# A change to a kernel

A Trainium2 kernel in raw Bass. Each change is traced through the code before it is run; then its result is given, and at the end why.

## The inputs

From the reference program:

~~~python
kernel_name = 'mk_xattn_ffn_d4_seqx_r8_fb5c23'
~~~

The reference program's inputs, by name, type and shape:

~~~text
x: float32 [128, 64, 128]
ctx_1024: float32 [128, 64, 128]
itok_SxS2_0_2016: int32 [64, 64]
mask_BxS2_ff1: float32 [128, 64]
mask_Bx1x1xS2_if1: int32 [128, 1, 1, 64]
L0_xattn_igate_w: float32 [8, 384]
L0_xattn_igate_b: float32 [8]
L0_xattn_fgate_w: float32 [8, 384]
L0_xattn_fgate_b: float32 [8]
L0_xattn_rpe: float32 [2017, 128]
L0_xattn_ln_w: float32 [128]
L0_xattn_ln_b: float32 [128]
L0_ffn_wf: float32 [128, 128]
L0_ffn_uf: float32 [128, 128]
L0_ffn_bf: float32 [128]
L0_ffn_wi: float32 [128, 128]
L0_ffn_ui: float32 [128, 128]
L0_ffn_bi: float32 [128]
L0_ffn_wc: float32 [128, 128]
L0_ffn_uc: float32 [128, 128]
L0_ffn_bc: float32 [128]
L0_ffn_wo: float32 [128, 128]
L0_ffn_uo: float32 [128, 128]
L0_ffn_bo: float32 [128]
L0_ffn_in_c: float32 [128]
L1_xattn_Wq: float32 [128, 16, 64]
L1_xattn_bq: float32 [16, 64]
L1_xattn_Wk: float32 [128, 16, 64]
L1_xattn_bk: float32 [16, 64]
L1_xattn_Wv: float32 [128, 16, 64]
L1_xattn_bv: float32 [16, 64]
L1_xattn_Wo: float32 [16, 64, 128]
L1_xattn_bo: float32 [128]
L1_ffn_Wr: float32 [8, 128]
L1_ffn_We: float32 [8, 128, 128]
L2_xattn_wq: float32 [128, 128]
L2_xattn_wk: float32 [128, 128]
L2_xattn_wv: float32 [128, 128]
L2_xattn_ln_gamma: float32 [128]
L2_xattn_ln_beta: float32 [128]
L2_xattn_dense_w: float32 [128, 128]
L2_xattn_dense_b: float32 [128]
L2_ffn_W_router: float32 [128, 4]
L2_ffn_W1: float32 [4, 128, 512]
L2_ffn_b1: float32 [4, 512]
L2_ffn_Wo: float32 [512, 128]
L2_ffn_bo: float32 [128]
L2_ffn_ln_gamma: float32 [128]
L2_ffn_ln_beta: float32 [128]
L3_xattn_Wq: float32 [128, 128]
L3_xattn_Wk: float32 [128, 128]
L3_xattn_Wv: float32 [128, 128]
L3_xattn_Wo: float32 [128, 128]
L3_ffn_gate_w: float32 [128, 8]
L3_ffn_fc_w: float32 [8, 128, 512]
L3_ffn_proj_w: float32 [8, 512, 128]
~~~

## The kernel

This version passes the check below. Parts that the changes do not touch are left out, as marked.

~~~python
from contextlib import ExitStack
import concourse.bass as bass
from concourse import mybir
F32 = mybir.dt.float32
BF16 = mybir.dt.bfloat16
I32 = mybir.dt.int32
ALU = mybir.AluOpType
ACT = mybir.ActivationFunctionType
AX_X = mybir.AxisListType.X
ds = bass.ds
P = 128
B, S, D = 128, 64, 128
TOK = B * S
NT = TOK // P
NG = NT // 4
GW = 4 * P
LN_EPS = 1e-5
H0, C0 = 8, 16
H1, C1 = 16, 64
HP1 = H1 // 2
# ... lines 21 to 25 left out
def tile_of(t, i):
    return t[:, ds(i, 1), :].rearrange("p a w -> p (a w)")
def tiles_of(t, i, n):
    return t[:, ds(i, n), :]
def skewed(eng, units, front, back):
    front(0, 0, 0)
    with eng.Fori(0, units // 2 - 1) as j:
        front(2 * j + 1, 1, j)
        back(2 * j, 0, j)
        front(2 * j + 2, 0, j + 1)
        back(2 * j + 1, 1, j)
    last = units // 2 - 1
    front(units - 1, 1, last)
    back(units - 2, 0, last)
    back(units - 1, 1, last)
def two_slots(eng, units, body):
    with eng.Fori(0, units // 2) as j:
        body(2 * j, 0, j)
        body(2 * j + 1, 1, j)
def pipelined(eng, units, steps):
    deepest = max(lag for lag, _ in steps)
    full = (deepest + 1) // 2 * 2
    def one_round(n, j=None):
        for lag, step in steps:
            if j is not None:
                step(2 * j + (n - lag), (n - lag) % 2, j + (n - lag) // 2)
            elif 0 <= n - lag < units:
                step(n - lag, (n - lag) % 2, (n - lag) // 2)
    for n in range(full):
        one_round(n)
    with eng.Fori(0, (units - full) // 2) as j:
# ... lines 57 to 62 stand in the diff
    with eng.Fori(0, units // 2 - 1) as j:
        second(2 * j, 0, j)
        first(2 * j + 1, 1, j)
        third(2 * j, 0, j)
        second(2 * j + 1, 1, j)
        first(2 * j + 2, 0, j + 1)
        third(2 * j + 1, 1, j)
    last = units // 2 - 1
    second(units - 2, 0, last)
    first(units - 1, 1, last)
    third(units - 2, 0, last)
    second(units - 1, 1, last)
    third(units - 1, 1, last)
class Chain:
    def __init__(self, eng, sem, base=0):
        self.eng, self.sem, self.base, self.n = eng, sem, base, 0
    def __call__(self, ins):
        self.n += 1
        ins.then_inc(self.sem, 1)
        self.eng.wait_ge(self.sem, self.base + self.n)
def free_at(u):
    return u + 1
def done_at(u, n=2):
    return u + 1 + n
def bcast_mid(ap, n):
    return ap.rearrange("p (a w) -> p a w", a=1).broadcast_to([ap.shape[0], n, ap.shape[1]])
def bcast_in(ap, n):
    return ap.rearrange("p (w a) -> p w a", a=1).broadcast_to([ap.shape[0], ap.shape[1], n])
class Stage:
# ... lines 92 to 101 left out
    def sb(self, name, shape, dt=F32):
        return self.ctx.enter_context(self.nc.sbuf_tensor(f"{self.name}_{name}", shape, dt))
    def ps(self, name, shape, dt=F32):
        return self.ctx.enter_context(self.nc.psum_tensor(f"{self.name}_{name}", shape, dt))
    def sem(self, name):
        self.sems.append(self.nc.alloc_semaphore(name=f"{self.name}_{name}"))
        return self.sems[-1]
class Resident:
    pass
def stage_setup(nc, R, A):
    with Stage(nc, "setup") as st:
        loaded, made, zeroed = st.sem("loaded"), st.sem("made"), st.sem("zeroed")
        with nc.Block() as block:
            @block.sync
            def _(sp):
                sp.dma_start(R.X[:], A["x"].rearrange("(i p) d -> p i d", p=P)).then_inc(loaded, 16)
                sp.wait_ge(loaded, 16)
            @block.vector
            def _(dve):
# ... lines 121 to 125 left out
                for h in range(2):
                    rows = slice(64 * h, 64 * h + 64)
                    for t in (R.same2, R.tri_incl, R.tri_strict):
                        dve.memset(t[rows, 64 * h:64 * h + 64], 1.0).then_inc(zeroed, 1)
                    dve.memset(R.vmask[rows, :, h, :], 1.0).then_inc(zeroed, 1)
# ... lines 131 to 133 left out
            def _(gp):
# ... lines 135 to 143 left out
                for h in range(2):
                    rows = slice(64 * h, 64 * h + 64)
# ... lines 146 to 159 left out
def stage_stats(nc, R, name, src=None, eps=LN_EPS):
    src = R.X if src is None else src
    with Stage(nc, name) as st:
        raw, t0, t1 = R.stats, R.t0, R.t1
        chain, rooted, var_ready = st.sem("chain"), st.sem("rooted"), st.sem("var_ready")
        with nc.Block() as block:
            @block.vector
            def _(dve):
                with dve.Fori(0, NG) as g:
                    for k in range(4):
                        i = g * 4 + k
                        dve.bn_stats(tile_of(raw, i), tile_of(src, i)).then_inc(chain, 1)
                dve.wait_ge(chain, NT)
                m0, v0, m1, v1 = (raw[:, :, c] for c in (1, 2, 4, 5))
                dve.tensor_tensor(R.mean[:], m0, m1, ALU.add).then_inc(chain, 1)
                dve.tensor_tensor(t0[:], m0, m1, ALU.subtract).then_inc(chain, 1)
                dve.tensor_tensor(t1[:], v0, v1, ALU.add).then_inc(chain, 1)
                dve.wait_ge(chain, NT + 3)
                dve.tensor_scalar(R.mean[:], R.mean[:], 0.5, None, ALU.mult).then_inc(chain, 1)
# ... lines 179 to 189 left out
def stage_norm_T(nc, R, name, w=None, E=0, logits=None, ctxT=None, w_ctx=(), bias=None):
    with Stage(nc, name) as st:
        xh = st.sb("xh", [P, 2, 4, P])
        ps = [st.ps(f"ps{k}", [P, GW]) for k in range(2)]
        normed, turned, moved = (st.sem(n) for n in ("normed", "turned", "moved"))
# ... lines 195 to 198 left out
            wload, prod, taken, ready = (st.sem(n) for n in ("wload", "prod", "taken", "ready"))
        if ctxT is not None:
# ... lines 201 to 203 left out
            cload = [st.sem(f"cload{k}") for k in range(2)]
        n_loads = 16 * (1 + (len(w_ctx) + 1 if ctxT is not None else 0))
        with nc.Block() as block:
            if w is not None:
                @block.sync
                def _(sp):
                    sp.dma_start(ws[:], w).then_inc(wload, 16)
                    if ctxT is not None:
# ... lines 212 to 214 left out
                        def body(g, s, j):
                            sp.wait_ge(prod, free_at(g))
                            sp.dma_start(cs[:, s, :], ctxT[:, ds(g * GW, GW)]).then_inc(cload[s], 16)
# ... lines 218 to 312 left out
def stage_hop(nc, R, A):
    NV = S // 2
# ... lines 315 to 317 left out
        rows = st.sb("rows", [P, NV, D])
# ... lines 319 to 325 left out
        rows_in, turned, spread, prod, moved = (st.sem(n) for n in ("rows_in", "turned", "spread", "prod", "moved"))
# ... lines 327 to 334 left out
                def body(r, s, j):
                    sp.wait_ge(moved, r * 4 + 4 + 4)
                    sp.dma_start(R.khop[:, ds(4 * r, 4), :], kh[:, s, :, :]).then_inc(stored[s], 16)
# ... lines 338 to 381 left out
                def body(r, s, j):
                    dve.wait_ge(prod, r * 4 + 4)
                    dve.tensor_copy(qv[:, s, :, :], q3[:, ds(4 * r, 4), :])
                    dve.wait_ge(turned, done_at(r))
                    for k in range(4):
                        sp = dve.tensor_tensor(bd[:, s, k, :, :], bcast_mid(rT[s][:, k * S:k * S + S], H0),
                                               bcast_in(R.bd16[:], S), ALU.mult)
                    sp.then_inc(spread, 1)
# ... lines 390 to 392 left out
        qT = st.sb("qT", [P, 2, P])
# ... lines 394 to 396 left out
        kbd = st.sb("kbd", [P, 2, 2, H0, S])
        vbd = st.sb("vbd", [P, 2, 2, D])
        dg = st.sb("dg", [P, 2, 512])
        arg = st.sb("arg", [P, 2, 512])
        dec = st.sb("dec", [P, 2, 512])
        cc = st.sb("cc", [P, 2, 512])
        cT = st.sb("cT", [P, 2, 512])
        psA = [st.ps(f"psA{k}", [P, 512]) for k in range(2)]
# ... lines 405 to 408 left out
        diag, bias_sum, scores, kspread, vspread, argd, decd, ccd, ct, ctm, hd, hm, mchain, cchain = (
            st.sem(n) for n in ("diag", "bias_sum", "scores", "kspread", "vspread", "argd", "decd", "ccd",
                                "ct", "ctm", "hd", "hm", "mchain", "cchain"))
        heads = lambda ap: ap.rearrange("p (h t) -> p h t", h=H0)
# ... lines 413 to 521 left out
def stage_headnorm(nc, R, A):
    N = NT * H0
    with Stage(nc, "headnorm") as st:
# ... lines 525 to 527 left out
        loaded, chain, ex, ready, rooted, squared, cent = (
            st.sem(n) for n in ("loaded", "chain", "ex", "ready", "rooted", "squared", "cent"))
        y = R.Y[:].rearrange("p i (h c) -> p (i h) c", c=C0)
        with nc.Block() as block:
# ... lines 532 to 536 left out
            def _(dve):
                link = Chain(dve, chain)
                rs, rm = (t[:].rearrange("p i h -> p (i h)") for t in (R.rowsum, R.rowmax))
# ... lines 540 to 563 left out
            def _(act):
                act.wait_ge(ready, 1)
                act.activation(en[:], t0[:], ACT.Exp, scale=-1.0).then_inc(ex, 1)
# ... lines 567 to 570 left out
def stage_scan(nc, R, A):
    NB = B // 8
    with Stage(nc, "scan") as st:
        wx = st.sb("wx", [P, 3, P])
        uc = st.sb("uc", [P, 3, P])
        bias = st.sb("bias", [P, 4])
# ... lines 577 to 580 left out
        ps = [[st.ps(f"ps{k}_{q}", [P, 512]) for q in range(3)] for k in range(2)]
        loaded, start, cstep, gact, part, xpart, hstep, freed, zero = (
            st.sem(n) for n in ("loaded", "start", "cstep", "gact", "part", "xpart", "hstep", "freed", "zero"))
        with nc.Block() as block:
            @block.sync
            def _(sp):
                sp.dma_start(wx[:], A["lstm_wT"].rearrange("n i m -> i n m")[:, 0:3, :]).then_inc(loaded, 16)
                sp.dma_start(uc[:], A["lstm_uT"].rearrange("n i m -> i n m")[:, 0:3, :]).then_inc(loaded, 16)
                with nc.allow_non_contiguous_dma("bias columns"):
                    sp.dma_start(bias[:], A["lstm_bT"]).then_inc(loaded, 16)
                    sp.dma_start(cin[:], A["in_c"].rearrange("(p a) -> p a", a=1)).then_inc(loaded, 16)
            @block.vector
            def _(dve):
                dve.memset(c[:], 0.0).then_inc(zero, 1)
                dve.wait_ge(loaded, 64)
                dve.wait_ge(zero, 1)
                dve.tensor_scalar(c[:, 0, :], c[:, 0, :], cin[:, 0:1], None, ALU.add).then_inc(cstep, 1)
                def body(t, s, j):
                    dve.wait_ge(gact, t * 3 + 1 + 48)
                    dve.wait_ge(cstep, t + 1)
                    dve.tensor_tensor(fc[:], gates[:, s, 0, :], c[:, s, :], ALU.mult).then_inc(part, 1)
                    dve.wait_ge(gact, t * 3 + 3 + 48)
                    dve.tensor_tensor(ig[:], gates[:, s, 1, :], gates[:, s, 2, :], ALU.mult).then_inc(part, 1)
                    dve.wait_ge(part, t * 2 + 2)
                    dve.tensor_tensor(c[:, 1 - s, :], fc[:], ig[:], ALU.add).then_inc(cstep, 1)
                two_slots(dve, B, body)
            @block.tensor
            def _(pe):
# ... lines 609 to 614 left out
                def steps(n, s, j):
                    for k in range(8):
                        t = n * 8 + k
                        pe.wait_ge(cstep, t + 1)
                        for q in range(3):
                            pe.matmul(ps[s][q][:, k * S:k * S + S], uc[:, q, :], c[:, k % 2, :], start=False,
                                      stop=True, skip_group_check=True).then_inc(hstep, 1)
                skewed(pe, NB, xparts, steps)
            @block.scalar
            def _(act):
                act.sem_inc(gact, 48)
                def steps(n, s, j):
                    for k in range(8):
                        t = n * 8 + k
                        for q, f in enumerate((ACT.Sigmoid, ACT.Sigmoid, ACT.Tanh)):
                            act.wait_ge(hstep, t * 3 + q + 1)
                            act.activation(gates[:, k % 2, q, :], ps[s][q][:, k * S:k * S + S], f,
                                           bias=bias[:, q:q + 1]).then_inc(gact, 1)
                two_slots(act, NB, steps)
        wo, uo = st.sb("wo", [P, P]), st.sb("uo", [P, P])
        hT = st.sb("hT", [P, 2, GW])
        cb = st.sb("cb", [P, S])
        ws = st.sem("ws")
        prod, tanhd, turned, added = (st.sem(n) for n in ("prod", "tanhd", "turned", "added"))
        with nc.Block() as block:
            @block.sync
            def _(sp):
                sp.dma_start(wo[:], A["lstm_wT"][3]).then_inc(ws, 16)
                sp.dma_start(uo[:], A["lstm_uT"][3]).then_inc(ws, 16)
            @block.tensor
            def _(pe):
# ... lines 646 to 648 left out
                def front(g, s, j):
                    pe.wait_ge(tanhd, free_at(g))
                    pe.matmul(ps[s][0][:], wo[:], R.XT[:, ds(g * GW, GW)], start=True, stop=False)
                    pe.matmul(ps[s][0][:].rearrange("p (b t) -> p b t", b=8), uo[:], bcast_mid(c[:, 0, :], 8),
                              start=False, stop=True).then_inc(prod, 1)
                def back(g, s, j):
                    pe.wait_ge(tanhd, done_at(g))
                    pe.wait_ge(added, free_at(g))
                    for k in range(4):
                        t = pe.transpose(ps[s][1][:, k * P:k * P + P], hT[:, s, k * P:k * P + P], R.ident[:])
                    t.then_inc(turned, 1)
                skewed(pe, NG, front, back)
            @block.scalar
            def _(act):
                act.sem_inc(tanhd, 2)
                def body(g, s, j):
                    act.wait_ge(prod, done_at(g))
                    act.wait_ge(turned, free_at(g))
                    act.activation(hT[:, s, :], ps[s][0][:], ACT.Tanh, bias=bias[:, 3:4]).then_inc(tanhd, 1)
                two_slots(act, NG, body)
            @block.vector
            def _(dve):
                dve.sem_inc(added, 2)
                def body(g, s, j):
                    dve.wait_ge(turned, done_at(g))
                    x = tiles_of(R.X, g * 4, 4)
                    dve.tensor_tensor(x, ps[s][1][:].rearrange("p (k d) -> p k d", k=4), x,
# ... lines 676 to 915 stand in the diff
        rev, eq, hot0, hot1, lg2 = (st.sb(n, [P, w]) for n, w in (
            ("rev", E), ("eq", N), ("hot0", N), ("hot1", N), ("lg2", N)))
        m0, m1, r, ex, w0, w1 = (st.sb(n, [P, NT]) for n in ("m0", "m1", "r", "ex", "w0", "w1"))
        ps = st.ps("ps", [P, 512])
        chain, ready, exd, revd, pos = (st.sem(n) for n in ("chain", "ready", "exd", "revd", "pos"))
        v = lambda t: t.rearrange("p (i e) -> p i e", e=E)
        with nc.Block() as block:
            @block.gpsimd
            def _(gp):
                gp.iota(rev[:].bitcast(I32), pattern=[[-1, E]], base=E, channel_multiplier=0).then_inc(revd, 1)
            @block.vector
            def _(dve):
                link = Chain(dve, chain)
                dve.wait_ge(revd, 1)
                link(dve.tensor_copy(rev[:], rev[:].bitcast(I32)))
                def first_largest(lg, m, hot):
                    link(dve.tensor_reduce(m[:], v(lg), AX_X, ALU.max))
                    link(dve.tensor_tensor(v(eq[:]), v(lg), bcast_in(m[:], E), ALU.is_equal))
                    link(dve.tensor_tensor(v(eq[:]), v(eq[:]), bcast_mid(rev[:], NT), ALU.mult))
                    link(dve.tensor_reduce(r[:], v(eq[:]), AX_X, ALU.max))
                    link(dve.tensor_tensor(v(hot), v(eq[:]), bcast_in(r[:], E), ALU.is_equal))
                first_largest(R.lg[:, 0:N], m0, hot0[:] if two else R.wt[:, 0:N])
                if two:
# ... lines 939 to 941 left out
                    dve.tensor_tensor(m1[:], m1[:], m0[:], ALU.subtract).then_inc(ready, 1)
                    dve.wait_ge(exd, 1)
                    link(dve.tensor_scalar(w0[:], ex[:], 1.0, None, ALU.add))
                    link(dve.reciprocal(w1[:], w0[:]))
# ... lines 946 to 948 left out
                    link(dve.tensor_tensor(v(hot0[:]), v(hot0[:]), bcast_in(w1[:], E), ALU.mult))
                    link(dve.tensor_tensor(v(hot1[:]), v(hot1[:]), bcast_in(w0[:], E), ALU.mult))
# ... lines 951 to 955 left out
            if two:
                @block.scalar
                def _(act):
                    act.wait_ge(ready, 1)
                    act.activation(ex[:], m1[:], ACT.Exp).then_inc(exd, 1)
# ... lines 961 to 965 left out
def stage_experts1(nc, R, A):
    with Stage(nc, "experts1") as st:
# ... lines 968 to 970 left out
        ps = [[st.ps(f"ps{k}_{h}", [P, 512]) for h in range(2)] for k in range(2)]
        wload, xload = st.sem("wload"), [st.sem("xload0"), st.sem("xload1")]
        prod, used, chain = st.sem("prod"), st.sem("used"), st.sem("chain")
        with nc.Block() as block:
            @block.sync
            def _(sp):
                sp.dma_start(we[:].rearrange("p (e f) -> p e f", e=E1), A["f1_we"].rearrange("e d f -> d e f")
                             ).then_inc(wload, 16)
                def body(i, s, j):
                    sp.wait_ge(prod, free_at(i))
                    sp.dma_start(xs[:, s, :], R.XT[:, ds(i * P, P)]).then_inc(xload[s], 16)
                two_slots(sp, NT, body)
            @block.tensor
            def _(pe):
                pe.sem_inc(prod, 2)
                pe.wait_ge(wload, 16)
                def body(i, s, j):
                    pe.wait_ge(xload[s], j * 16 + 16)
                    pe.wait_ge(used, i + 1)
                    for h in range(2):
                        m = pe.matmul(ps[s][h][:], xs[:, s, :], we[:, h * 512:h * 512 + 512], start=True, stop=True)
                    m.then_inc(prod, 1)
                two_slots(pe, NT, body)
            @block.vector
            def _(dve):
                dve.sem_inc(used, 2)
                dve.sem_inc(chain, 2)
                def body(i, s, j):
                    dve.wait_ge(prod, done_at(i))
                    for e in range(E1):
                        dve.wait_ge(chain, i * 9 + max(e + 1, 2))
                        prev = tile_of(R.X, i) if e == 0 else acc[:, e % 2, :]
                        src = ps[s][e // 4][:, (e % 4) * D:(e % 4) * D + D]
                        w = R.wt[:, ds(i * E1 + e, 1)]
                        if e == 1:
                            m = dve.tensor_scalar(acc[:, 1, :], src, w, None, ALU.mult)
                        else:
                            m = dve.scalar_tensor_tensor(out=acc[:, e % 2, :], in0=src, scalar=w, in1=prev,
                                                         op0=ALU.mult, op1=ALU.add)
                        m.then_inc(chain, 1)
                    dve.wait_ge(chain, i * 9 + E1 + 2)
                    dve.sem_inc(used, 1)
                    dve.tensor_tensor(tile_of(R.X, i), acc[:, 0, :], acc[:, 1, :], ALU.add).then_inc(chain, 1)
                two_slots(dve, NT, body)
def stage_project2(nc, R, A, qkv, mean, rstd, nbias):
    N = 3 * NT
    with Stage(nc, "project2") as st:
        w3 = st.sb("w3", [P, 3, D])
        cT, xh, xT = (st.sb(n, [P, 2, GW]) for n in ("cT", "xh", "xT"))
# ... lines 1020 to 1023 left out
        wload, cload = st.sem("wload"), [st.sem("cload0"), st.sem("cload1")]
        normed, turned, xtm, prod, copied, statd, var_ready, rooted, chain = (
            st.sem(n) for n in ("normed", "turned", "xtm", "prod", "copied", "statd", "var_ready", "rooted", "chain"))
        with nc.Block() as block:
            @block.sync
            def _(sp):
                for n, a in enumerate((A["l2_wq"], A["l2_wk"], A["l2_wv"])):
                    sp.dma_start(w3[:, n, :], a).then_inc(wload, 16)
                def body(g, s, j):
                    sp.wait_ge(prod, g * 4 + 1)
                    sp.dma_start(cT[:, s, :], A["ctxT"][:, ds(g * GW, GW)]).then_inc(cload[s], 16)
# ... lines 1035 to 1117 left out
        qT = st.sb("qT", [P, 2, P])
# ... lines 1119 to 1121 left out
        psK = st.ps("psK", [P, 2, 512])
        psT, psA, psO = ([st.ps(f"{n}{k}", [P, 512]) for k in range(2)] for n in ("psT", "psA", "psO"))
# ... lines 1124 to 1138 left out
                def norm(i, s, j):
                    act.wait_ge(featd, free_at(i))
                    for n in range(3):
                        m = act.activation(n3[:, s, n, :], qkv[:, ds(i, 1), n * D:n * D + D].rearrange(
                            "p a d -> p (a d)"), ACT.Identity, bias=nbias[:, ds(i * 3 + n, 1)],
                            scale=rstd[:, ds(i * 3 + n, 1)])
                    m.then_inc(n3d, 1)
# ... lines 1146 to 1236 left out
def stage_experts2(nc, R, A):
    NC = I2 // P
# ... lines 1239 to 1241 left out
        wo = st.sb("wo", [P, NC, D])
        bo = st.sb("bo", [1, D])
        xh = st.sb("xh", [P, 2, 4, D])
# ... lines 1245 to 1249 left out
        psT, psH, psY = ([st.ps(f"{n}{k}", [P, 512]) for k in range(2)] for n in ("psT", "psH", "psY"))
        psB = st.ps("psB", [P, 512])
        wload = st.sem("wload")
        normed, masked, turned, tmoved, hot, hotm, hid, act_d, yd, added = (
            st.sem(n) for n in ("normed", "masked", "turned", "tmoved", "hot", "hotm", "hid", "act_d", "yd", "added"))
# ... lines 1255 to 1382 left out
        wq, wkv, wo = st.sb("wq", [P, D]), st.sb("wkv", [P, 2 * D]), st.sb("wo", [P, D])
        mask = st.sb("mask", [P, D])
        cT = st.sb("cT", [P, 2, GW])
        qT = st.sb("qT", [P, 2, GW])
# ... lines 1387 to 1390 left out
        psK = [st.ps(f"psK{k}", [P, 512]) for k in range(2)]
        psM = [st.ps(f"psM{k}", [P, 512]) for k in range(2)]
        psG = [st.ps(f"psG{k}", [P, 512]) for k in range(2)]
        psY = st.ps("psY", [P, 512])
        wload, cload = st.sem("wload"), [st.sem("cload0"), st.sem("cload1")]
        qd, qm, kd, km, md, mm, gd, gmv, yd, added, ready = (
            st.sem(n) for n in ("qd", "qm", "kd", "km", "md", "mm", "gd", "gmv", "yd", "added", "ready"))
# ... lines 1398 to 1404 left out
                def body(g, s, j):
                    sp.wait_ge(kd, 2 * g + 2)
                    sp.dma_start(cT[:, s, :], A["ctxT"][:, ds(g * GW, GW)]).then_inc(cload[s], 16)
# ... lines 1408 to 1506 left out
def stage_experts3(nc, R, A):
    NC = I3 // P
# ... lines 1509 to 1513 left out
        psY = [st.ps(f"psY{k}", [P, 512]) for k in range(2)]
        wload, hid, gelud, yd, used = (st.sem(n) for n in ("wload", "hid", "gelud", "yd", "used"))
# ... lines 1516 to 1529 left out
                def project(g, e):
                    pe.wait_ge(gelud, (g * E3 + e) * NC + NC + 4)
                    pe.wait_ge(used, (g * E3 + e) * 4 + 4)
                    for k in range(4):
                        for c in range(NC):
                            m = pe.matmul(psY[e % 2][:, k * P:k * P + P], hT[:, e % 2, c, k * P:k * P + P],
                                          proj[:, e, c, :], start=(c == 0), stop=(c == NC - 1))
                    m.then_inc(yd, 1)
# ... lines 1538 to 1570 left out
def program(nc, A, out, stop=None, start=0):
    ctx = ExitStack()
    with ctx:
        def sb(name, shape, dt=F32):
            return ctx.enter_context(nc.sbuf_tensor(name, shape, dt))
        R = Resident()
        R.X = sb("X", [P, NT, D])
        R.ident, R.same2, R.tri_incl, R.tri_strict = (
            sb(n, [P, P]) for n in ("ident", "same2", "tri_incl", "tri_strict"))
        R.ident_bf, R.causal = sb("ident_bf", [P, P], BF16), sb("causal", [P, 512], BF16)
        R.delta, R.ones = sb("delta", [P, S]), sb("ones", [P, 512])
        R.bd16, R.bd16q = sb("bd16", [P, H0]), sb("bd16q", [P, H0])
        R.bd8 = sb("bd8", [P, H2, C2])
        R.vmask = sb("vmask", [P, 4, 2, C0])
        R.vmask128 = R.vmask[:].rearrange("p a b c -> p (a b c)")
        R.stats, R.t0, R.t1 = sb("stats", [P, NT, 6]), sb("t0", [P, NT]), sb("t1", [P, NT])
        R.mean, R.rstd = sb("mean", [P, NT]), sb("rstd", [P, NT])
        R.cs, R.g = sb("cs", [P, NT * H0]), sb("g", [P, NT, H0])
        R.rowmax, R.rowsum = sb("rowmax", [P, NT, H0]), sb("rowsum", [P, NT, H0])
        R.khop = nc.dram_tensor("khop", (B, S, H0 * S), F32, kind="Internal").ap()
# ... lines 1591 to 1618 left out
        R.lg, R.wt = sb("lg", [P, 512]), sb("wt", [P, 512])
# ... lines 1620 to 1643 left out
        R.XT = sb("XT5", [P, TOK])
# ... lines 1645 to 1696 left out
    A = {
        name: nc.dram_tensor(f"in_{name}", a.shape, mybir.dt.from_np(a.dtype), kind="ExternalInput").ap()
        for name, a in arrays.items()}
# ... lines 1700 to 1709 left out
~~~

## The check

Each version is built for the chip and then run in the instruction-level simulator with its race detector on. The run must end, and the outputs must be finite and agree with the reference within bounds. A version can fail by a data race, a semaphore race, a deadlock, NaN or inf, wrong values, a read of memory that it has not written, or a refusal by the build. The simulator fills memory that was never written with NaN and refuses most reads of bytes that still belong to an earlier tile. The race detector takes semaphore waits and drains, with what follows from them, as order. Queue order serves between TensorE's matmuls and transposes, except in the row-tile case below; on another engine it does not order a compute instruction's write after an earlier compute instruction's read, whatever the distance. It also counts as data races, when nothing orders them, two engines on one PSUM bank and 32-partition quadrant, reads included; two matmuls from different row tiles of one tiling mode into one bank and quadrant; and two Pool instructions in which different Q7 cores both read or both write the same 16 partitions, the cores being counted from each operand's start partition. A wait on an engine's compute instruction covers its earlier compute instructions. Most reads of SBUF or PSUM bytes last written under another tensor's name are refused, padding included.

## Change 1, to the kernel above

~~~diff
--- before.py
+++ after.py
@@ -57,6 +57,23 @@
         one_round(full, j)
         one_round(full + 1, j)
     for n in range(units, units + deepest):
+        one_round(n)
+def octets(eng, total, steps):
+    lags = [lag for lag, _ in steps]
+    before = (max(lags) + 7) // 8 * 8
+    def one_round(n, j=None):
+        for lag, step in steps:
+            c = n - lag
+            if j is not None:
+                step(8 * j + c, c, j)
+            elif 0 <= c < total:
+                step(c, c, 0)
+    for n in range(min(lags), before):
+        one_round(n)
+    with eng.Fori(0, (total - 8 - before) // 8) as j:
+        for k in range(8):
+            one_round(before + k, j)
+    for n in range(total - 8, total + max(lags)):
         one_round(n)
 def three_steps(eng, units, first, second, third):
     first(0, 0, 0)
@@ -676,240 +693,255 @@
                                       ALU.add).then_inc(added, 1)
                 two_slots(dve, NG, body)
 def stage_attend(nc, R, A):
-    NH = 8
+    NU, UW = NT // 2, 2 * P
+    NKQ = 9
+    AHEAD = 6
     with Stage(nc, "attend") as st:
         wq, wk, wv = (st.sb(n, [P, H1 * C1]) for n in ("wq", "wk", "wv"))
         wo = st.sb("wo", [P, HP1, D])
         bq, bk, bv = (st.sb(n, [P, HP1]) for n in ("bq", "bk", "bv"))
         bo, row = st.sb("bo", [1, D]), st.sb("row", [1, D])
-        xh = st.sb("xh", [P, 2, 4, P])
-        xT = st.sb("xT", [P, GW])
-        cT = st.sb("cT", [P, 2, GW])
-        c2 = st.sb("c2", [P, 8, 2, S])
-        qT = st.sb("qT", [P, HP1, GW])
-        kbd = st.sb("kbd", [P, HP1, 8, 2, S])
-        vbd = st.sb("vbd", [P, 8, HP1, 2, C1])
-        top = st.sb("top", [P, 2, 8])
-        tot, rs = st.sb("tot", [P, 2, 8]), st.sb("rs", [P, 2, 8])
+        xh, xT = st.sb("xh", [P, 2, P]), st.sb("xT", [P, UW])
+        cT = st.sb("cT", [P, 2, UW])
+        c2 = st.sb("c2", [P, 2, 4, 2, S])
+        qT = st.sb("qT", [P, 2, HP1, UW])
+        kbd = st.sb("kbd", [P, 2, HP1, 4, 2, S])
+        vbd = st.sb("vbd", [P, 2, 4, HP1, 2, C1])
+        top, tot, rs = st.sb("top", [P, 2, 8]), st.sb("tot", [P, 4, 8]), st.sb("rs", [P, 4, 8])
         arg, pr, pT, o, oT = (st.sb(n, [P, 2, 512]) for n in ("arg", "pr", "pT", "o", "oT"))
-        psA = [st.ps(f"psA{k}", [P, 512]) for k in range(2)]
         psS = [st.ps(f"psS{k}", [P, 512]) for k in range(2)]
-        psP, psO, psV, psY = (st.ps(n, [P, 512]) for n in ("psP", "psO", "psV", "psY"))
-        wload, cload = st.sem("wload"), [st.sem("cload0"), st.sem("cload1")]
-        values_in = st.sem("values_in")
-        normed, a_full, a_free, zero, rowd, rowm, biasd, group_s, group_v = (
-            st.sem(n) for n in ("normed", "a_full", "a_free", "zero", "rowd", "rowm", "biasd", "group_s", "group_v"))
-        s_done, argd, expd, sumd, ptd, ptm, pvd, od, otd, otm, yd, added, chain = (
-            st.sem(n) for n in ("s_done", "argd", "expd", "sumd", "ptd", "ptm", "pvd", "od", "otd", "otm",
-                                "yd", "added", "chain"))
-        NA = 1 + 8 + 8 + 16
+        psK, psB, psP, psO, psV, psY = (st.ps(n, [P, 512]) for n in ("psK", "psB", "psP", "psO", "psV", "psY"))
+        wload, cload, c2load = st.sem("wload"), *([st.sem(f"{n}{k}") for k in range(2)] for n in ("cload", "c2load"))
+        (normed, kq_full, kq_free, v_full, v_free, k_used, q_used, t_done, v_used, zero, rowd, rowm, biasd) = (
+            st.sem(n) for n in ("normed", "kq_full", "kq_free", "v_full", "v_free", "k_used", "q_used", "t_done",
+                                "v_used", "zero", "rowd", "rowm", "biasd"))
+        (s_done, topd, argd, expd, totd, sumd, ptd, ptm, pvd, od, otd, otm, yd, added) = (
+            st.sem(n) for n in ("s_done", "topd", "argd", "expd", "totd", "sumd", "ptd", "ptm", "pvd", "od", "otd",
+                                "otm", "yd", "added"))
         heads = lambda ap: ap.rearrange("p (h t) -> p h t", h=8)
+        lo, hi = slice(0, 64), slice(64, P)
+        unit = lambda c, j: 2 * j + c // 4
+        slot = lambda c: c // 4 % 2
+        place = lambda c: (slot(c), c % 4 // 2, c % 2)
+        before = lambda i: i + 2
         with nc.Block() as block:
             @block.sync
             def _(sp):
                 for w, a in ((wq, A["a1_wq"]), (wk, A["a1_wk"]), (wv, A["a1_wv"]), (wo, A["a1_wo"]), (bq, A["a1_bqT"]),
                              (bk, A["a1_bkT"]), (bv, A["a1_bvT"]), (bo, A["a1_bo"])):
                     sp.dma_start(w[:], a).then_inc(wload, 16)
-                def body(g, s, j):
-                    sp.wait_ge(group_s, free_at(g))
-                    src = A["ctxT"][:, ds(g * GW, GW)]
-                    sp.dma_start(cT[:, s, :], src).then_inc(cload[s], 16)
-                    sp.wait_ge(values_in, g + 1)
+                def load_c(u, s, j):
+                    sp.wait_ge(k_used, free_at(u))
+                    sp.dma_start(cT[:, s, :], A["ctxT"][:, ds(u * UW, UW)]).then_inc(cload[s], 16)
+                def load_c2(u, s, j):
+                    sp.wait_ge(v_used, free_at(u))
                     for h in range(2):
-                        sp.dma_start(c2[:, :, h, :], src.rearrange("p (b t) -> p b t", b=8)).then_inc(cload[s], 16)
-                two_slots(sp, NG, body)
+                        sp.dma_start(c2[:, s, :, h, :], A["ctxT"][:, ds(u * UW, UW)].rearrange(
+                            "p (b t) -> p b t", b=4)).then_inc(c2load[s], 16)
+                pipelined(sp, NU, ((1, load_c2), (0, load_c)))
             @block.gpsimd
             def _(gp):
                 gp.memset(kbd[:], 0.0).then_inc(zero, 1)
                 gp.memset(vbd[:], 0.0).then_inc(zero, 1)
             @block.tensor
             def _(pe):
-                pe.sem_inc(values_in, 1)
-                for q in (s_done, group_s):
+                for q in (s_done, pvd):
+                    pe.sem_inc(q, AHEAD)
+                for q in (ptd, otd, yd, k_used, v_used):
                     pe.sem_inc(q, 2)
-                for q in (ptd, pvd, otd, yd):
-                    pe.sem_inc(q, 2)
+                for q in (t_done, q_used):
+                    pe.sem_inc(q, 1)
                 pe.wait_ge(wload, 128)
                 for h in range(HP1):
                     m = pe.matmul(psY[0:1, 0:D], bv[:, h:h + 1], wo[:, h, :], start=(h == 0), stop=(h == HP1 - 1))
                 m.then_inc(rowd, 1)
                 pe.wait_ge(rowm, 1)
-                def body(g, s, j):
-                    na = [0]
-                    def bank():
-                        pe.wait_ge(a_free, g * NA + na[0] + 1)
-                        na[0] += 1
-                        return psA[(s + na[0] - 1) % 2]
-                    pe.wait_ge(normed, g + 1)
-                    b = bank()
-                    for k in range(4):
-                        t = pe.transpose(b[:, k * P:k * P + P], xh[:, s, k, :], R.ident[:])
-                    t.then_inc(a_full, 1)
-                    pe.wait_ge(cload[s], j * 48 + 48)
-                    for h in range(HP1):
-                        b = bank()
-                        pe.matmul(b[:], wk[:, h * P:h * P + P], cT[:, s, :], start=True, stop=True).then_inc(a_full, 1)
-                    pe.wait_ge(a_free, g * NA + 1 + 2)
-                    for h in range(HP1):
-                        b = bank()
-                        pe.matmul(b[:], wq[:, h * P:h * P + P], xT[:], start=True, stop=True).then_inc(a_full, 1)
-                    for n in range(8):
-                        for h in range(2):
-                            b = bank()
-                            pe.matmul(b[:], c2[:, n, :, :].rearrange("p a t -> p (a t)"), wv[:, h * 512:h * 512 + 512], start=True,
-                                      stop=True).then_inc(a_full, 1)
-                    pe.wait_ge(a_free, g * NA + NA + 2)
-                    pe.sem_inc(values_in, 1)
-                    def scores(n):
-                        pe.wait_ge(argd, g * NH + n + 1)
-                        for b in range(2):
-                            for k in range(4):
-                                h, nb = (n % 2) * 4 + k, (n // 2) * 2 + b
-                                m = pe.matmul(psS[n % 2][64 * b:64 * b + 64, k * P:k * P + P],
-                                              qT[:, h, nb * S:nb * S + S],
-                                              kbd[:, h, nb, :, :].rearrange("p a t -> p (a t)"),
-                                              start=True, stop=True)
-                        m.then_inc(s_done, 1)
-                    def turn_p(n):
-                        pe.wait_ge(expd, g * NH + n + 1 + 2)
-                        pe.wait_ge(ptm, g * NH + n + 1)
+                def project_kq(part):
+                    def step(i, c, j):
+                        u, s, m = unit(c, j), slot(c), c % 4
+                        n = 2 * (m % 2) + part
+                        if part == 2:
+                            if m != 1:
+                                return
+                            pe.wait_ge(normed, u + 1)
+                            pe.wait_ge(kq_free, u * NKQ + 4 + 1)
+                            for k in range(2):
+                                t = pe.transpose(psK[:, k * P:k * P + P], xh[:, k, :], R.ident[:])
+                            t.then_inc(kq_full, 1)
+                            pe.sem_inc(t_done, 1)
+                            return
+                        w, x = (wk, cT[:, s, :]) if m < 2 else (wq, xT[:])
+                        if m == 0 and part == 0:
+                            pe.wait_ge(cload[s], (2 * j + c // 4 - s) * 8 + 16)
+                        pe.wait_ge(kq_free, u * NKQ + (n if m < 2 else n + 5) + 1)
+                        for a in range(2):
+                            h = 2 * n + a
+                            p = pe.matmul(psK[:, a * UW:a * UW + UW], w[:, h * P:h * P + P], x, start=True, stop=True)
+                        p.then_inc(kq_full, 1)
+                        if n == 3:
+                            pe.sem_inc(k_used if m < 2 else q_used, 1)
+                    return step
+                def project_v(h):
+                    def step(i, c, j):
+                        s, b = slot(c), c % 4
+                        if b == 0 and h == 0:
+                            pe.wait_ge(c2load[s], (2 * j + c // 4 - s) * 16 + 32)
+                        pe.wait_ge(v_free, i * 2 + h + 1)
+                        pe.matmul(psB[:], c2[:, s, b, :, :].rearrange("p a t -> p (a t)"),
+                                  wv[:, h * 512:h * 512 + 512], start=True, stop=True).then_inc(v_full, 1)
+                        if b == 3 and h == 1:
+                            pe.sem_inc(v_used, 1)
+                    return step
+                def scores(i, c, j):
+                    s, t, half = place(c)
+                    pe.wait_ge(kq_free, unit(c, j) * NKQ + NKQ + 1)
+                    pe.wait_ge(argd, free_at(i))
+                    for b in range(2):
                         for k in range(4):
-                            t = pe.transpose(psP[:, k * P:k * P + P], pr[:, n % 2, k * P:k * P + P], R.ident[:])
-                        t.then_inc(ptd, 1)
-                    def values(n):
-                        pe.wait_ge(ptm, g * NH + n + 1 + 1)
-                        pe.wait_ge(od, g * NH + n + 2)
-                        for b in range(2):
-                            for k in range(4):
-                                h, nb = (n % 2) * 4 + k, (n // 2) * 2 + b
-                                m = pe.matmul(psV[64 * b:64 * b + 64, k * P:k * P + P],
-                                              pT[:, n % 2, k * P + 64 * b:k * P + 64 * b + 64],
-                                              vbd[:, nb, h, :, :].rearrange("p a t -> p (a t)"),
-                                              start=True, stop=True)
-                        m.then_inc(pvd, 1)
-                    def turn_o(n):
-                        pe.wait_ge(od, g * NH + n + 3)
-                        pe.wait_ge(otm, g * NH + n + 1)
+                            h, nb = half * 4 + k, t * 2 + b
+                            m = pe.matmul(psS[c % 2][64 * b:64 * b + 64, k * P:k * P + P], qT[:, s, h, nb * S:nb * S + S],
+                                          kbd[:, s, h, nb, :, :].rearrange("p a t -> p (a t)"), start=True, stop=True)
+                    m.then_inc(s_done, 1)
+                def turn_p(i, c, j):
+                    pe.wait_ge(expd, done_at(i))
+                    pe.wait_ge(ptm, before(i))
+                    for k in range(4):
+                        t = pe.transpose(psP[:, k * P:k * P + P], pr[:, c % 2, k * P:k * P + P], R.ident[:])
+                    t.then_inc(ptd, 1)
+                def values(i, c, j):
+                    s, t, half = place(c)
+                    pe.wait_ge(ptm, done_at(i))
+                    pe.wait_ge(od, before(i))
+                    pe.wait_ge(v_free, (i + 2 * t + 1 - c % 4) * 2 + 3)
+                    for b in range(2):
                         for k in range(4):
-                            t = pe.transpose(psO[:, k * P:k * P + P], o[:, n % 2, k * P:k * P + P], R.ident[:])
-                        t.then_inc(otd, 1)
-                    def project(n):
-                        pe.wait_ge(otm, g * NH + n + 1 + 1)
-                        if n % 2 == 0:
-                            pe.wait_ge(added, g * 4 + n // 2 + 1)
-                            pe.matmul(psY[:, 0:D], R.ones[0:1, 0:P], row[:], start=True, stop=False)
-                        for k in range(4):
-                            m = pe.matmul(psY[:, 0:D], oT[:, n % 2, k * P:k * P + P], wo[:, (n % 2) * 4 + k, :],
-                                          start=False, stop=(n % 2 == 1 and k == 3))
-                        m.then_inc(yd, 1)
-                    for n in range(NH + 4):
-                        for lag, step in enumerate((scores, turn_p, values, turn_o, project)):
-                            if 0 <= n - lag < NH:
-                                step(n - lag)
-                    pe.wait_ge(yd, g * NH + NH + 2)
-                    pe.sem_inc(group_s, 1)
-                two_slots(pe, NG, body)
+                            h, nb = half * 4 + k, t * 2 + b
+                            m = pe.matmul(psV[64 * b:64 * b + 64, k * P:k * P + P],
+                                          pT[:, c % 2, k * P + 64 * b:k * P + 64 * b + 64],
+                                          vbd[:, s, nb, h, :, :].rearrange("p a t -> p (a t)"), start=True, stop=True)
+                    m.then_inc(pvd, 1)
+                def turn_o(i, c, j):
+                    pe.wait_ge(od, done_at(i))
+                    pe.wait_ge(otm, before(i))
+                    for k in range(4):
+                        t = pe.transpose(psO[:, k * P:k * P + P], o[:, c % 2, k * P:k * P + P], R.ident[:])
+                    t.then_inc(otd, 1)
+                def project(i, c, j):
+                    pe.wait_ge(otm, done_at(i))
+                    if c % 2 == 0:
+                        pe.wait_ge(added, 4 * j + c // 2 + 1)
+                        pe.matmul(psY[:, 0:D], R.ones[0:1, 0:P], row[:], start=True, stop=False)
+                    for k in range(4):
+                        m = pe.matmul(psY[:, 0:D], oT[:, c % 2, k * P:k * P + P], wo[:, (c % 2) * 4 + k, :],
+                                      start=False, stop=(c % 2 == 1 and k == 3))
+                    m.then_inc(yd, 1)
+                octets(pe, 2 * NT, ((5, values), (-4, project_kq(0)), (3, turn_p), (1, project_v(0)), (7, turn_o),
+                                    (-4, project_kq(1)), (9, project), (1, project_v(1)), (0, scores),
+                                    (-4, project_kq(2))))
             @block.scalar
             def _(act):
-                act.sem_inc(a_free, 2)
-                act.sem_inc(expd, 2)
-                act.sem_inc(ptm, 1)
-                act.sem_inc(otm, 1)
+                for q in (expd, ptm, otm):
+                    act.sem_inc(q, 2)
+                for q in (kq_free, v_free):
+                    act.sem_inc(q, 1)
                 act.wait_ge(rowd, 1)
                 act.wait_ge(zero, 2)
                 act.wait_ge(biasd, 1)
-                def body(g, s, j):
-                    na = [0]
-                    def moved(src, dsts, **kw):
-                        act.wait_ge(a_full, g * NA + na[0] + 1)
-                        for dst, rows in dsts:
-                            f = ACT.Identity if kw else ACT.Copy
-                            bias = {"bias": kw["bias"][rows, :]} if kw else {}
-                            if kw.get("scale"):
-                                bias["scale"] = kw["scale"]
-                            m = act.activation(dst, src(psA[(s + na[0]) % 2][rows, :]), f, **bias)
-                        m.then_inc(a_free, 1)
-                        na[0] += 1
-                    allr, lo, hi = slice(0, P), slice(0, 64), slice(64, P)
-                    same = lambda ap: ap
-                    moved(same, [(xT[:], allr)])
-                    toks = lambda ap: ap.rearrange("p (b t) -> p b t", b=8)
-                    for h in range(HP1):
-                        moved(toks, [(kbd[lo, h, :, 0, :], lo), (kbd[hi, h, :, 1, :], hi)], bias=bk[:, h:h + 1])
-                    for h in range(HP1):
-                        moved(same, [(qT[:, h, :], allr)], bias=bq[:, h:h + 1], scale=C1 ** -0.5)
-                    for n in range(8):
-                        for h in range(2):
-                            act.wait_ge(a_full, g * NA + na[0] + 1)
-                            src = psA[(s + na[0]) % 2][:].rearrange("p (k a d) -> p k a d", k=4, a=2)
-                            act.activation(vbd[lo, n, 4 * h:4 * h + 4, 0, :], src[lo, :, 0, :], ACT.Copy)
-                            act.activation(vbd[hi, n, 4 * h:4 * h + 4, 1, :], src[hi, :, 1, :],
-                                           ACT.Copy).then_inc(a_free, 1)
-                            na[0] += 1
-                    def exps(n):
-                        act.wait_ge(argd, g * NH + n + 1 + 2)
-                        act.wait_ge(ptd, g * NH + n + 1)
-                        act.wait_ge(sumd, g * NH + n + 1)
-                        act.activation(pr[:, n % 2, :], arg[:, n % 2, :], ACT.Exp).then_inc(expd, 1)
-                    def move_p(n):
-                        act.wait_ge(ptd, g * NH + n + 1 + 2)
-                        act.wait_ge(pvd, g * NH + n + 1)
-                        act.activation(pT[:, n % 2, :], psP[:], ACT.Copy).then_inc(ptm, 1)
-                    def move_o(n):
-                        act.wait_ge(otd, g * NH + n + 1 + 2)
-                        act.wait_ge(yd, g * NH + n + 1)
-                        act.activation(oT[:, n % 2, :], psO[:], ACT.Copy).then_inc(otm, 1)
-                    for n in range(NH + 3):
-                        for lag, step in enumerate((exps, move_p, None, move_o)):
-                            if step and 0 <= n - lag < NH:
-                                step(n - lag)
-                two_slots(act, NG, body)
+                def move_kq(part):
+                    def step(i, c, j):
+                        u, s, m = unit(c, j), slot(c), c % 4
+                        n = 2 * (m % 2) + part
+                        if part == 2:
+                            if m == 1:
+                                act.wait_ge(kq_full, u * NKQ + 4 + 1)
+                                act.wait_ge(q_used, u + 1)
+                                act.activation(xT[:], psK[:, 0:UW], ACT.Copy).then_inc(kq_free, 1)
+                            return
+                        act.wait_ge(kq_full, u * NKQ + (n if m < 2 else n + 5) + 1)
+                        if n == 0:
+                            act.wait_ge(s_done, u * 4 - 5 + 1 + AHEAD)
+                        for a in range(2):
+                            h, src = 2 * n + a, psK[:, a * UW:a * UW + UW]
+                            if m < 2:
+                                src = src.rearrange("p (b t) -> p b t", b=4)
+                                act.activation(kbd[lo, s, h, :, 0, :], src[lo, :, :], ACT.Identity, bias=bk[lo, h:h + 1])
+                                p = act.activation(kbd[hi, s, h, :, 1, :], src[hi, :, :], ACT.Identity,
+                                                   bias=bk[hi, h:h + 1])
+                            else:
+                                p = act.activation(qT[:, s, h, :], src, ACT.Identity, bias=bq[:, h:h + 1],
+                                                   scale=C1 ** -0.5)
+                        p.then_inc(kq_free, 1)
+                    return step
+                def move_v(h):
+                    def step(i, c, j):
+                        s, b = slot(c), c % 4
+                        act.wait_ge(v_full, i * 2 + h + 1)
+                        act.wait_ge(pvd, unit(c, j) * 4 - 5 + 1 + AHEAD)
+                        src = psB[:].rearrange("p (k a d) -> p k a d", k=4, a=2)
+                        act.activation(vbd[lo, s, b, 4 * h:4 * h + 4, 0, :], src[lo, :, 0, :], ACT.Copy)
+                        act.activation(vbd[hi, s, b, 4 * h:4 * h + 4, 1, :], src[hi, :, 1, :],
+                                       ACT.Copy).then_inc(v_free, 1)
+                    return step
+                def exps(i, c, j):
+                    act.wait_ge(argd, done_at(i))
+                    act.wait_ge(ptd, free_at(i))
+                    act.wait_ge(totd, free_at(i))
+                    act.activation(pr[:, c % 2, :], arg[:, c % 2, :], ACT.Exp).then_inc(expd, 1)
+                def move_p(i, c, j):
+                    act.wait_ge(ptd, done_at(i))
+                    act.wait_ge(pvd, i - 2 + 1 + AHEAD)
+                    act.activation(pT[:, c % 2, :], psP[:], ACT.Copy).then_inc(ptm, 1)
+                def move_o(i, c, j):
+                    act.wait_ge(otd, done_at(i))
+                    act.wait_ge(yd, free_at(i))
+                    act.activation(oT[:, c % 2, :], psO[:], ACT.Copy).then_inc(otm, 1)
+                octets(act, 2 * NT, ((4, move_p), (2, exps), (-4, move_kq(0)), (8, move_o), (1, move_v(0)),
+                                     (-4, move_kq(1)), (1, move_v(1)), (-4, move_kq(2))))
             @block.vector
             def _(dve):
-                dve.sem_inc(argd, 2)
-                dve.sem_inc(sumd, 2)
-                dve.sem_inc(od, 2)
+                for q in (argd, totd, od):
+                    dve.sem_inc(q, 2)
+                dve.sem_inc(sumd, 4)
                 dve.sem_inc(added, 1)
                 dve.wait_ge(rowd, 1)
                 dve.tensor_tensor(row[:], psY[0:1, 0:D], bo[:], ALU.add).then_inc(rowm, 1)
                 dve.tensor_scalar(bq[:], bq[:], C1 ** -0.5, None, ALU.mult).then_inc(biasd, 1)
-                def norm(g, s, j):
-                    dve.wait_ge(group_s, free_at(g))
-                    for k in range(4):
-                        i = g * 4 + k
-                        m = dve.tensor_scalar(xh[:, s, k, :], tile_of(R.X, i), R.mean[:, ds(i, 1)],
-                                              R.rstd[:, ds(i, 1)], ALU.subtract, ALU.mult)
+                def norm(i, c, j):
+                    if c % 4:
+                        return
+                    u = unit(c, j)
+                    dve.wait_ge(t_done, u + 1)
+                    for k in range(2):
+                        t = u * 2 + k
+                        m = dve.tensor_scalar(xh[:, k, :], tile_of(R.X, t), R.mean[:, ds(t, 1)],
+                                              R.rstd[:, ds(t, 1)], ALU.subtract, ALU.mult)
                     m.then_inc(normed, 1)
-                def body(g, s, j):
-                    link = Chain(dve, chain, g * NH * 2)
-                    def soft(n):
-                        dve.wait_ge(s_done, g * NH + n + 1 + 2)
-                        dve.wait_ge(argd, g * NH + n + 1)
-                        link(dve.tensor_reduce(top[:, n % 2, :], heads(psS[n % 2][:]), AX_X, ALU.max))
-                        dve.wait_ge(expd, g * NH + n + 1)
-                        dve.tensor_tensor(heads(arg[:, n % 2, :]), heads(psS[n % 2][:]),
-                                          bcast_in(top[:, n % 2, :], S), ALU.subtract).then_inc(argd, 1)
-                    def sums(n):
-                        dve.wait_ge(expd, g * NH + n + 1 + 2)
-                        dve.wait_ge(od, g * NH + n + 1)
-                        link(dve.tensor_reduce(tot[:, n % 2, :], heads(pr[:, n % 2, :]), AX_X, ALU.add))
-                        dve.reciprocal(rs[:, n % 2, :], tot[:, n % 2, :]).then_inc(sumd, 1)
-                    def scale(n):
-                        dve.wait_ge(pvd, g * NH + n + 1 + 2)
-                        dve.wait_ge(sumd, g * NH + n + 1 + 2)
-                        dve.wait_ge(otd, g * NH + n + 1)
-                        dve.tensor_tensor(heads(o[:, n % 2, :]), heads(psV[:]), bcast_in(rs[:, n % 2, :], C1),
-                                          ALU.mult).then_inc(od, 1)
-                    def add(n):
-                        if n % 2:
-                            i = g * 4 + n // 2
-                            dve.wait_ge(yd, g * NH + n + 1 + 2)
-                            dve.tensor_tensor(tile_of(R.X, i), psY[:, 0:D], tile_of(R.X, i), ALU.add).then_inc(added, 1)
-                    for n in range(NH + 4):
-                        for lag, step in enumerate((soft, sums, scale, None, add)):
-                            if step and 0 <= n - lag < NH:
-                                step(n - lag)
-                skewed(dve, NG, norm, body)
+                def soft(i, c, j):
+                    dve.wait_ge(s_done, i + 1 + AHEAD)
+                    dve.wait_ge(argd, before(i))
+                    dve.tensor_reduce(top[:, c % 2, :], heads(psS[c % 2][:]), AX_X, ALU.max).then_inc(topd, 1)
+                    dve.wait_ge(topd, i + 1)
+                    dve.wait_ge(expd, free_at(i))
+                    dve.tensor_tensor(heads(arg[:, c % 2, :]), heads(psS[c % 2][:]),
+                                      bcast_in(top[:, c % 2, :], S), ALU.subtract).then_inc(argd, 1)
+                def sums(i, c, j):
+                    dve.wait_ge(expd, done_at(i))
+                    dve.wait_ge(sumd, i + 1)
+                    dve.tensor_reduce(tot[:, c % 4, :], heads(pr[:, c % 2, :]), AX_X, ALU.add).then_inc(totd, 1)
+                    dve.wait_ge(totd, done_at(i))
+                    dve.reciprocal(rs[:, c % 4, :], tot[:, c % 4, :]).then_inc(sumd, 1)
+                def scale(i, c, j):
+                    dve.wait_ge(pvd, i + 1 + AHEAD)
+                    dve.wait_ge(sumd, i + 1 + 4)
+                    dve.wait_ge(otd, free_at(i))
+                    dve.tensor_tensor(heads(o[:, c % 2, :]), heads(psV[:]), bcast_in(rs[:, c % 4, :], C1),
+                                      ALU.mult).then_inc(od, 1)
+                def add(i, c, j):
+                    if c % 2:
+                        t = 4 * j + c // 2
+                        dve.wait_ge(yd, done_at(i))
+                        dve.tensor_tensor(tile_of(R.X, t), psY[:, 0:D], tile_of(R.X, t), ALU.add).then_inc(added, 1)
+                octets(dve, 2 * NT, ((6, scale), (10, add), (3, sums), (1, soft), (-4, norm)))
 def stage_route(nc, R, name, E, two, capacity):
     N = NT * E
     with Stage(nc, name) as st:
~~~

### Trace

1. Diff, hunk by hunk.
 - New helper `octets`: an eight-step software pipeline that allows negative lags.
 - `stage_attend` buffers: units of 256 tokens (`NU`=32, `UW`=256). `xh`, `xT` and `cT` shrink; `c2`, `qT`, `kbd`, `vbd` gain a two-slot axis; `tot` and `rs` get four slots. PSUM is now psS×2, psK, psB, psP, psO, psV, psY.
 - Semaphores: the `a_full`/`a_free`/`group_*`/`values_in`/`chain` family goes. `kq_*`, `v_*`, `k_used`, `q_used`, `t_done`, `v_used`, `topd`, `totd`, `c2load` arrive.
 - SP: separate `load_c` and `load_c2`. Pool: the same two memsets.
 - PE, ACT, DVE: per-step functions driven by `octets`.

2. `octets` by hand. TOK=8192, NT=64, total=128.
 - PE: lags -4..9, before=16. The prologue runs n=-4..15, the loop 13 times 8 rounds (16..119), the tail 120..136.
 - ACT: max lag 8, before=8, 14 trips, n=8..119.
 - DVE: max lag 10, before=16.
 - For lag -4, the loop's last c+8j is 123 and the tail supplies 124..127. Every index runs once. `unit` = 2j + c//4, and `slot` ignores j because 8j is two units.

3. Space. `kbd` is 2·8·4·2·64·4 = 32768 bytes, as before; `vbd` and `qT` are also unchanged, and the others shrink or stay. PSUM has eight one-bank tensors. Stage semaphores go from 26 to 32.

4. Load counts. Unit u in slot s: `cload[s]` reaches (u-s)*8+16, which for u=3, s=1 is 32, the slot's second load. `c2load` gets two DMAs, so (u-s)*16+32, 64 for u=3. The waits ask for the full sums.

5. Is psK ordered? Indices per unit are 0..3 for k, 4 for the transposes, 5..8 for q. PE waits `kq_free` ≥ u*9+idx+1 with one preset, so every earlier move is done. `scores` waits u*9+10, all nine moves. Ordered. psB uses the same rule with `v_free`; `values` asks 2·idx+3 where idx is the chunk of batch 2t+1, so both batches of the pair are moved.

6. Are slots of `kbd`, `qT` and `vbd` rewritten too early? `move_kq` waits `s_done` ≥ 4u-4+AHEAD: scores through unit u-2 are done. `move_v` waits `pvd` ≥ 4u-4+AHEAD, the same for values. The zero halves of both slots come from Pool under `zero`.

7. Softmax slots.
 - `scores(i)` waits `argd` for i-2 before rewriting psS.
 - `exps(i)` waits `ptd` and `totd` for i-2 before rewriting `pr`.
 - `rs[c%4]` is rewritten by the reciprocal of i while `scale(i-4)` read it on the same DVE. In that round `scale(i-3)` comes first and waits `pvd` for values i-3; PE issued those after `od` reached i-1, which is scale(i-4) done. Ordered.
 - `tot` is held by `sumd` ≥ i+1, reciprocal i-4.
 - `oT`, `pT`, `o` follow `yd`, `pvd`, `otd` at distance two.
 - psY: the even `project` waits `added` ≥ t+1, all prior adds.

8. Can it deadlock? PE round n needs ACT `expd` from round n-1 and `ptm` from rounds n-1 and n, DVE `od` for scale(n-6) in DVE round n, which itself needs PE round n-1. ACT round n's leading steps need PE and DVE round n-1, then `kq_full` in PE order. Transposes at n=4u-3 need norm at DVE 4u-4. `load_c2(u)` needs V products at PE round 4u-4 and is wanted at 4u+1. No cycle appears.

9. Now the removed block. Before, PE ran `pe.wait_ge(yd, g * NH + NH + 2)` and then `pe.sem_inc(group_s, 1)`, and `pe.wait_ge(a_free, g * NA + NA + 2)` ahead of `pe.sem_inc(values_in, 1)`. Those waits made the matmuls finish before the bare increment. The new `pe.sem_inc(t_done, 1)`, `pe.sem_inc(k_used if m < 2 else q_used, 1)` and `pe.sem_inc(v_used, 1)` follow directly on the matmul or transpose. Does such an increment prove the reads finished? The Trainium skill's page "PSUM — Partial Sum Buffer" says a sequencer instruction waits only for earlier instructions to be dispatched, so an increment there can fire while a matmul is in flight; completion is signalled by an increment attached to the matmul, or on a drain. Each released buffer has to be tested for another order.

10. `q_used`: ACT writes `xT` for unit u after `kq_full` ≥ u*9+5, attached to unit u's transposes. The q matmuls of u-1 are earlier on PE, so that wait covers them. Closed without `q_used`.

11. `t_done`: norm of u+1 runs in DVE round 4u, after `soft(4u-1)` waited `s_done`; PE's transposes of u were in round 4u-3, before those scores. For u≥1 this covers them. For unit 1, DVE round 0 runs no soft (c=-1). Its only wait is `dve.wait_ge(t_done, u + 1)` with value 2: preset 1 plus the bare increment after unit 0's transposes. DVE then writes `xh[:, k, :]`, which those transposes read. Nothing else orders them.

12. `k_used`: `load_c(2)` rewrites `cT[:, 0]` after `k_used` ≥ 3, the bare increment after unit 0's last K matmul. SP's preceding `load_c2(1)` waits `v_used` ≥ 2, the preset. No completion is implied.

13. `v_used`: `load_c2(2)` waits `v_used` ≥ 3, issued right after `pe.matmul(psB[:], c2[:, s, b, ...], ...)` with b=3, h=1. It writes `c2[:, 0]`, which that matmul reads. `v_full` is waited by ACT, not SP. This repeats for every later unit, with SP having no other wait on PE.

14. Could the checker's rule that a wait covers an engine's earlier instructions rescue it? That holds for a wait on an instruction which completes on the engine; a bare sequencer increment is not one by the page cited. How the builder emits `sem_inc` is not printed, so some doubt remains.

15. Weighing: indices, slot distances, space and progress hold. The open places are `xh` at unit 1, then `cT` and `c2` reuse, all released by increments unattached to the reading matmuls. The first met is the `xh` write against unit 0's transposes. The forecast is a data race.

Verdict before the run: it fails with a data race (chance of passing: 36 in 100).

### Result

The version failed with a data race.

~~~text
RaceCondition: Single-core race (core 0)
WRITE(attend_cT) without proper synchronization with prior op READ(attend_cT) which is PE instruction #1921, but this WRITE is only synchronized with PE instructions through #1919. The current op is SDMA packets on HWDGE queue of SP (qSPDynamicHW) engines 0,1,2,3,4,5,6,7,8,9,10,11,12,13,14,15 (#380 on engine 0).
Prior Instruction I-3365 :  PE Matmult out=[dt.float32@attend_psK_set+256:[[512, 128], [1, 256]]] in=[dt.float32@attend_cT_set:[[512, 128], [1, 256]], dt.float32@attend_wk_set+896:[[1024, 128], [1, 128]]] start_tensor_calc=True stop_tensor_calc=True tile_size=(128, 128) tile_position=(0, 0)  update:S[attend_kq_full]++1
Current Instruction I-3311 :  SP DMACopy out=[dt.float32@attend_cT_set:[[512, 128], [1, 256]], R64[SP_bcreg0_lo:SP_bcreg0_hi]] in=[dt.float32@in_ctxT_set:R[SP_tmp_3309][[8192, 128], [1, 256]], R64[SP_bcreg0_lo:SP_bcreg0_hi]] queue=qSPDynamicHW mode=Copy oob_is_err=True cce_op=AluOpType.bypass single_packet=False ant_dge_precooked=True  update:S[attend_cload0]+=16
~~~

## Trying a fix

Step 12 found this fault: `load_c(2)` (#380, `cT` slot 0) against unit 0's last K matmul, `wk`+896, h=7, #1921. `kq_free` ≥ 4 covers only h=5, #1919. Steps 11 and 13 name the same slip for `xh` and `c2`; these bare increments need completion waits or an explicit drain.

~~~diff
--- before.py
+++ after.py
@@ -769,4 +769,5 @@
                                 t = pe.transpose(psK[:, k * P:k * P + P], xh[:, k, :], R.ident[:])
                             t.then_inc(kq_full, 1)
+                            pe.wait_ge(kq_full, u * NKQ + 4 + 1)
                             pe.sem_inc(t_done, 1)
                             return
@@ -780,4 +781,5 @@
                         p.then_inc(kq_full, 1)
                         if n == 3:
+                            pe.wait_ge(kq_full, u * NKQ + (n if m < 2 else n + 5) + 1)
                             pe.sem_inc(k_used if m < 2 else q_used, 1)
                     return step
@@ -791,4 +793,5 @@
                                   wv[:, h * 512:h * 512 + 512], start=True, stop=True).then_inc(v_full, 1)
                         if b == 3 and h == 1:
+                            pe.wait_ge(v_full, i * 2 + h + 1)
                             pe.sem_inc(v_used, 1)
                     return step
~~~

Each bare increment now follows a wait for the completion count of the reading matmul or transpose: `kq_full` at 9u+4, 9u+5 and 9u+9, `v_full` at 2i+2. Neither semaphore has a preset. PE waits only for work it has already issued, so no new cycle between engines arises, and no semaphore or buffer is added. The remaining risk is a second race that the `cT` report hid, for instance in the softmax slots. Chance of passing: 85 in 100.

The patched version passed the check.

The passed check bears out that completion waits before the bare increments close the race; the patched version was not run on a chip. The patch cures the fault for `cT`, `xh` and `c2`. It adds more order than needed on `q_used`, which step 10 had already found covered, so that wait could go. No run tested a hunk alone. PE now stops at each release until the matmul or transposes before it finish.

## Why change 1 failed

The page "PSUM — Partial Sum Buffer" gives the deciding rule: a standalone sequencer increment follows dispatch, not completion.

Before the change, `group_s` was raised only after `pe.wait_ge(yd, g * NH + NH + 2)`, and `values_in` only after a wait on `a_free`. Those waits held each release back until the readers had finished.

A chip is exposed too by the same rule, since the DMA may be released while the matmul is still reading. Whether bytes would actually be corrupted was not run.

The trace in hindsight. The forecast was right. Step 9 decided it, and step 12 names the reported pair.

False steps:
- Step 15, "The first met is the `xh` write": the message names `cT`. In PE round -3 the index 3 K matmuls and their `k_used` increment precede unit 0's transposes and `t_done`.
- Step 3, "the others shrink or stay": `tot` and `rs` grow from two to four slots.
- Step 13, "SP having no other wait on PE": SP also waits `k_used`, though that is bare as well.

Step 14's doubt about `sem_inc` is settled, because the checker did not count the bare increment as covering the matmul before it. The `xh` and `c2` pairs were not reported. The patched version orders both, with waits on `kq_full` and `v_full`.

To carry over. When a rewrite releases a buffer by a bare `sem_inc` after a TensorE matmul, check whether some wait reaches an increment attached to that matmul or to a later matmul or transpose, or one on a drain, directly or through the consumer of the output, or whether an explicit drain stands between the matmul and the `sem_inc`. With several such releases, their order in the issuing stream is a hint to which race is reported first, not a rule: the writes that they release run on other queues.
